# First version of a raw Bass sandwich block (layernorm, attention, layernorm, ternary gated FFN) with split float32r matmuls and hand-written semaphores on all engines

A Trainium2 kernel in raw Bass, reviewed for correctness before it was run.

## The reference

~~~python
import numpy as np
import jax
import jax.numpy as jnp
def _softmax(x, axis=-1):
    return jax.nn.softmax(x, axis=axis)
def _gelu(x):
    return jax.nn.gelu(x, approximate=True)
def _silu(x):
    return jax.nn.silu(x)
def _sigmoid(x):
    return jax.nn.sigmoid(x)
def _layernorm(x, axis=-1, eps=1e-05):
    m = jnp.mean(x, axis=axis, keepdims=True)
    v = jnp.var(x, axis=axis, keepdims=True)
    return (x - m) / jnp.sqrt(v + eps)
def _scatter_add(tgt, idx, src, axis=0):
    return tgt.at[idx].add(src)
def _segment_sum(src, seg, n):
    return jax.ops.segment_sum(src, seg, n)
kernel_name = 'mk_sandwich_d1_jaxref_r8_614a85'
def setup_inputs(seed: int=0):
    np.random.seed(seed)
    _w = jnp.asarray
    def _L0_attn_setup():
        import jax, jax.numpy as jnp
        import numpy as np
        DIM = 128
        key = jax.random.key(seed)
        kx, kw = jax.random.split(key)
        x = jax.random.normal(kx, (4, 256, DIM), dtype=jnp.float32)
        W_qkv = jax.random.normal(kw, (3 * DIM, DIM), dtype=jnp.float32) * DIM ** (-0.5)
        return {'x': x, 'W_qkv': W_qkv}
    _L0_attn_in = _L0_attn_setup()
    def _L0_ffn_setup():
        import jax, jax.numpy as jnp
        import numpy as np
        D_IN, D_HID = (128, 512)
        def _ternary(key, shape):
            return jax.random.randint(key, shape, -1, 2).astype(jnp.float32)
        def _tlin(x, w, s):
            return jnp.einsum('bsi,oi->bso', x, w) * s
        key = jax.random.key(seed)
        ks = jax.random.split(key, 12)
        inv = lambda fan: 1.0 / np.sqrt(fan).astype(np.float32)
        return {'x': jax.random.normal(ks[0], (4, 256, D_IN), dtype=jnp.float32), 'w1_w': _ternary(ks[1], (D_HID, D_IN)), 'w1_s': jax.random.uniform(ks[2], (D_HID,), dtype=jnp.float32) * inv(D_IN), 'w2_w': _ternary(ks[3], (D_HID, D_IN)), 'w2_s': jax.random.uniform(ks[4], (D_HID,), dtype=jnp.float32) * inv(D_IN), 'h1_w': _ternary(ks[5], (D_HID, D_HID)), 'h1_s': jax.random.uniform(ks[6], (D_HID,), dtype=jnp.float32) * inv(D_HID), 'h2_w': _ternary(ks[7], (D_HID, D_HID)), 'h2_s': jax.random.uniform(ks[8], (D_HID,), dtype=jnp.float32) * inv(D_HID), 'w3_w': _ternary(ks[9], (D_IN, D_HID)), 'w3_s': jax.random.uniform(ks[10], (D_IN,), dtype=jnp.float32) * inv(D_HID)}
    _L0_ffn_in = _L0_ffn_setup()
    _d = {'L0_attn_x': _L0_attn_in['x'], 'L0_attn_W_qkv': _L0_attn_in['W_qkv'], 'L0_ffn_w1_w': _L0_ffn_in['w1_w'], 'L0_ffn_w1_s': _L0_ffn_in['w1_s'], 'L0_ffn_w2_w': _L0_ffn_in['w2_w'], 'L0_ffn_w2_s': _L0_ffn_in['w2_s'], 'L0_ffn_h1_w': _L0_ffn_in['h1_w'], 'L0_ffn_h1_s': _L0_ffn_in['h1_s'], 'L0_ffn_h2_w': _L0_ffn_in['h2_w'], 'L0_ffn_h2_s': _L0_ffn_in['h2_s'], 'L0_ffn_w3_w': _L0_ffn_in['w3_w'], 'L0_ffn_w3_s': _L0_ffn_in['w3_s']}
    _x0 = _d['L0_attn_x']
    _d['L0_attn_x'] = jax.random.normal(jax.random.fold_in(jax.random.key(seed), 1), (8, 256, 128), dtype=_x0.dtype)
    del _x0
    return _d
def reference(L0_attn_x, L0_attn_W_qkv, L0_ffn_w1_w, L0_ffn_w1_s, L0_ffn_w2_w, L0_ffn_w2_s, L0_ffn_h1_w, L0_ffn_h1_s, L0_ffn_h2_w, L0_ffn_h2_s, L0_ffn_w3_w, L0_ffn_w3_s):
    def _L0_attn_ref(x, W_qkv):
        import jax, jax.numpy as jnp
        import numpy as np
        DIM = 128
        qkv = jnp.einsum('bnd,ed->bne', x, W_qkv)
        B, N, _ = qkv.shape
        qkv = qkv.reshape(B, N, 3, DIM).transpose(2, 0, 1, 3)
        q, k, v = (qkv[0], qkv[1], qkv[2])
        scale = DIM ** (-0.5)
        attn = jnp.einsum('bnd,bmd->bnm', q * scale, k)
        attn = jax.nn.softmax(attn, axis=-1)
        out = jnp.einsum('bnm,bmd->bnd', attn, v)
        return out
    def _L0_ffn_ref(x, w1_w, w1_s, w2_w, w2_s, h1_w, h1_s, h2_w, h2_s, w3_w, w3_s):
        import jax, jax.numpy as jnp
        import numpy as np
        D_IN, D_HID = (128, 512)
        def _ternary(key, shape):
            return jax.random.randint(key, shape, -1, 2).astype(jnp.float32)
        def _tlin(x, w, s):
            return jnp.einsum('bsi,oi->bso', x, w) * s
        h = jax.nn.silu(_tlin(x, w1_w, w1_s)) * _tlin(x, w2_w, w2_s)
        h = jax.nn.gelu(_tlin(h, h1_w, h1_s), approximate=False)
        h = jax.nn.gelu(_tlin(h, h2_w, h2_s), approximate=False)
        return _tlin(h, w3_w, w3_s)
    x = L0_attn_x
    x = x + _layernorm(_L0_attn_ref(_layernorm(x, axis=-1), L0_attn_W_qkv), axis=-1)
    x = x + _layernorm(_L0_ffn_ref(_layernorm(x, axis=-1), L0_ffn_w1_w, L0_ffn_w1_s, L0_ffn_w2_w, L0_ffn_w2_s, L0_ffn_h1_w, L0_ffn_h1_s, L0_ffn_h2_w, L0_ffn_h2_s, L0_ffn_w3_w, L0_ffn_w3_s), axis=-1)
    return x
_drawn_inputs = setup_inputs
def setup_inputs(seed=0):
    import zlib
    import numpy as np
    out = dict(_drawn_inputs(seed))
    spreads = {}
    factors = {}
    for name, (base, spread) in spreads.items():
        noise = np.random.default_rng([zlib.crc32(name.encode()), seed]).standard_normal(out[name].shape)
        drawn = base * np.exp(spread * noise) if base else spread * noise
        out[name] = jnp.asarray(drawn.astype(out[name].dtype))
    for name, factor in factors.items():
        out[name] = (out[name] * factor).astype(out[name].dtype)
    return out
~~~

## The kernel

A first version; none has passed the check yet.

The kernel computes the whole layer for 2048 tokens in four blocks of 512, with all weights resident in SBUF. Every large product runs as three float32r matmuls over hi and lo parts, so it keeps near-fp32 accuracy. Wq and Wk are folded into one matrix, the softmax division is absorbed into the next layernorm through `eps_s2`, and mean shifts are deferred to the final bias `y_shift`. The front of later blocks is interleaved with the FFN of the current one, using eight fixed PSUM banks and counted semaphores.

~~~python
from contextlib import ExitStack
import numpy as np
import concourse.bass as bass
from concourse import mybir
P = 128
BATCHES, SEQ, D = 8, 256, 128
HID = 512
TILES = BATCHES * SEQ // P
TB = 4
TOK = TB * P
BLOCKS = TILES // TB
KT = HID // P
EPS = 1e-5
SCALE = float(D) ** -0.5
S_W1, S_W2, S_H1, S_H2, S_W3 = 0, KT, 2 * KT, 3 * KT, 4 * KT
N_SCALES = 4 * KT + 1
def sandwich_kernel(nc, x, w_attn, w12, h1, h2, w3, scales, out):
    f32, f32r = mybir.dt.float32, mybir.dt.float32r
    ACT, ALU = mybir.ActivationFunctionType, mybir.AluOpType
    AX = mybir.AxisListType.X
    x_view = x.rearrange("g (p j) d -> p g (j d)", j=2)
    out_view = out.rearrange("g (p j) d -> p g (j d)", j=2)
    ctx = ExitStack()
    with ctx:
        def sb(name, shape, dt=f32):
            return ctx.enter_context(nc.sbuf_tensor(name, shape, dt))
        def bank(name):
            return ctx.enter_context(nc.psum_tensor(name, [P, 512], f32))
        def sem(name):
            return ctx.enter_context(nc.semaphore(name))
        wa_raw = sb("wa_raw", [P, 3 * D])
        w12_raw = sb("w12_raw", [P, 2 * HID])
        h1_raw, h2_raw = sb("h1_raw", [P, KT, HID]), sb("h2_raw", [P, KT, HID])
        w3_raw = sb("w3_raw", [P, KT * D])
        sc = sb("sc", [P, N_SCALES])
        qk = sb("qk", [P, D])
        qk_hi, qk_lo = sb("qk_hi", [P, D], f32r), sb("qk_lo", [P, D], f32r)
        wv_hi, wv_lo = sb("wv_hi", [P, D], f32r), sb("wv_lo", [P, D], f32r)
        w12_hi, w12_lo = sb("w12_hi", [P, 2 * HID], f32r), sb("w12_lo", [P, 2 * HID], f32r)
        h1_hi, h1_lo = sb("h1_hi", [P, KT, HID], f32r), sb("h1_lo", [P, KT, HID], f32r)
        h2_hi, h2_lo = sb("h2_hi", [P, KT, HID], f32r), sb("h2_lo", [P, KT, HID], f32r)
        w3_hi, w3_lo = sb("w3_hi", [P, KT * D], f32r), sb("w3_lo", [P, KT * D], f32r)
        ident = sb("ident", [P, P])
        minus_half = sb("minus_half", [P, TB])
        xs = sb("xs", [P, TILES, D])
        x1 = sb("x1", [P, TILES, D])
        outs = sb("outs", [P, TILES, D])
        xn = sb("xn", [P, TB, D])
        xn2 = sb("xn2", [P, TB, D])
        probs = sb("probs", [P, TB, SEQ])
        y_n = sb("y_n", [P, TB, D])
        v_hi, v_lo = sb("v_hi", [P, TB, D], f32r), sb("v_lo", [P, TB, D], f32r)
        stats = sb("stats", [P, 4, TB, 6])
        mv = sb("mv", [P, 4, TB, 2])
        ve = sb("ve", [P, 4, TB])
        rstd = sb("rstd", [P, 4, TB])
        neg_max = sb("neg_max", [P, TB])
        sums = sb("sums", [P, TB])
        eps_s2 = sb("eps_s2", [P, TB])
        o_shift = sb("o_shift", [P, TILES])
        y_shift = sb("y_shift", [P, TB])
        LN_X, LN_O, LN_X1, LN_Y = range(4)
        xT_hi, xT_lo = sb("xT_hi", [P, TOK], f32r), sb("xT_lo", [P, TOK], f32r)
        gT_hi, gT_lo = sb("gT_hi", [P, TOK], f32r), sb("gT_lo", [P, TOK], f32r)
        pT_hi, pT_lo = sb("pT_hi", [P, 2, TOK], f32r), sb("pT_lo", [P, 2, TOK], f32r)
        x2T_hi, x2T_lo = sb("x2T_hi", [P, TOK], f32r), sb("x2T_lo", [P, TOK], f32r)
        silu1 = sb("silu1", [P, 2, TOK])
        act_full = sb("act_full", [P, 4, TOK])
        a1_hi, a1_lo = sb("a1_hi", [P, KT, TOK], f32r), sb("a1_lo", [P, KT, TOK], f32r)
        a2_hi, a2_lo = sb("a2_hi", [P, KT, TOK], f32r), sb("a2_lo", [P, KT, TOK], f32r)
        a3_hi, a3_lo = sb("a3_hi", [P, KT, TOK], f32r), sb("a3_lo", [P, KT, TOK], f32r)
        yT = sb("yT", [P, TOK])
        F = [bank(f"F{i}") for i in range(4)]
        A = [bank(f"A{i}") for i in range(4)]
        x_loaded = [sem(f"x_loaded{b}") for b in range(BLOCKS)]
        wa_loaded, w12_loaded, sc_loaded = sem("wa_loaded"), sem("w12_loaded"), sem("sc_loaded")
        h1_loaded, h2_loaded, w3_loaded = sem("h1_loaded"), sem("h2_loaded"), sem("w3_loaded")
        zeroed, ident_ready = sem("zeroed"), sem("ident_ready")
        qk_summed, qk_copied, qk_split, qk_ready = sem("qk_summed"), sem("qk_copied"), sem("qk_split"), sem("qk_ready")
        wv_split, wv_ready = sem("wv_split"), sem("wv_ready")
        w12_split, w12_ready = sem("w12_split"), sem("w12_ready")
        h1_split, h1_ready = sem("h1_split"), sem("h1_ready")
        h2_split, h2_ready = sem("h2_split"), sem("h2_ready")
        w3_split, w3_ready = sem("w3_split"), sem("w3_ready")
        chain = sem("vector_chain")
        var_ready = [sem(f"var_ready{i}") for i in range(4)]
        rstd_ready = [sem(f"rstd_ready{i}") for i in range(4)]
        xn_ready, xT_in_psum, xT_hi_ready, xT_ready = sem("xn_ready"), sem("xT_in_psum"), sem("xT_hi_ready"), sem("xT_ready")
        gT_in_psum, gT_hi_ready, gT_ready = sem("gT_in_psum"), sem("gT_hi_ready"), sem("gT_ready")
        v_in_psum, v_hi_ready, v_ready = sem("v_in_psum"), sem("v_hi_ready"), sem("v_ready")
        scores_ready, max_ready, probs_ready, sums_ready = sem("scores_ready"), sem("max_ready"), sem("probs_ready"), sem("sums_ready")
        pT_in_psum, pT_hi_ready, pT_ready = sem("pT_in_psum"), sem("pT_hi_ready"), sem("pT_ready")
        o_in_psum, x1_ready, xn2_ready = sem("o_in_psum"), sem("x1_ready"), sem("xn2_ready")
        x2T_in_psum, x2T_hi_ready, x2T_ready = sem("x2T_in_psum"), sem("x2T_hi_ready"), sem("x2T_ready")
        up_in_psum, silu_ready, a1_full, a1_hi_ready, a1_ready = sem("up_in_psum"), sem("silu_ready"), sem("a1_full"), sem("a1_hi_ready"), sem("a1_ready")
        h1_in_psum, a2_full, a2_hi_ready, a2_ready = sem("h1_in_psum"), sem("a2_full"), sem("a2_hi_ready"), sem("a2_ready")
        h2_in_psum, a3_full, a3_hi_ready, a3_ready = sem("h2_in_psum"), sem("a3_full"), sem("a3_hi_ready"), sem("a3_ready")
        yT_in_psum, yT_ready, y_in_psum = sem("yT_in_psum"), sem("yT_ready"), sem("y_in_psum")
        y_shift_ready, yn_ready, out_ready, out_stored = sem("y_shift_ready"), sem("yn_ready"), sem("out_ready"), sem("out_stored")
        block = ctx.enter_context(nc.Block())
        @block.sync
        def _(sp):
            def load_x(b):
                sp.dma_start(xs[:, TB * b:TB * (b + 1), :].rearrange("p (g j) d -> p g (j d)", j=2),
                             x_view[:, 2 * b:2 * b + 2, :]).then_inc(x_loaded[b], 16)
            load_x(0)
            sp.dma_start(wa_raw[:, :], w_attn).then_inc(wa_loaded, 16)
            load_x(1)
            sp.dma_start(w12_raw[:, :], w12).then_inc(w12_loaded, 16)
            sp.dma_start(sc[:, :], scales).then_inc(sc_loaded, 16)
            sp.dma_start(h1_raw[:, :, :], h1.rearrange("(k p) o -> p k o", p=P)).then_inc(h1_loaded, 16)
            load_x(2)
            sp.dma_start(h2_raw[:, :, :], h2.rearrange("(k p) o -> p k o", p=P)).then_inc(h2_loaded, 16)
            load_x(3)
            sp.dma_start(w3_raw[:, :], w3).then_inc(w3_loaded, 16)
            for b in range(BLOCKS):
                sp.wait_ge(out_ready, b + 1)
                sp.dma_start(out_view[:, 2 * b:2 * b + 2, :],
                             outs[:, TB * b:TB * (b + 1), :].rearrange("p (g j) d -> p g (j d)", j=2)).then_inc(out_stored, 16)
            sp.wait_ge(out_stored, 16 * BLOCKS)
        @block.gpsimd
        def _(pool):
            nc.gpsimd.memset(ident[:, :], 0.0).then_inc(zeroed, 1)
            nc.gpsimd.memset(minus_half[:, :], -0.5).then_inc(zeroed, 1)
            pool.wait_ge(zeroed, 2)
            nc.gpsimd.affine_select(out=ident[:, :], in_=ident[:, :], compare_op=ALU.not_equal, fill=1.0, base=0,
                                    pattern=[[-1, P]], channel_multiplier=1).then_inc(ident_ready, 1)
            def rsqrt(ln, b):
                pool.wait_ge(var_ready[ln], b + 1)
                nc.gpsimd.tensor_tensor(rstd[:, ln, :], ve[:, ln, :], minus_half[:, :], ALU.pow).then_inc(rstd_ready[ln], 1)
            def split_weights(raw, hi, loaded, split):
                pool.wait_ge(loaded, 16)
                nc.gpsimd.tensor_copy(hi, raw).then_inc(split, 1)
            def hi_part(b, o, full, dst, full_sem, hi_sem, used_sem, uses):
                if b > 0 and o == 0:
                    pool.wait_ge(used_sem, uses * b)
                pool.wait_ge(full_sem, KT * b + o + 1)
                nc.gpsimd.tensor_copy(dst[:, o, :], full).then_inc(hi_sem, 1)
            def last_add(b):
                pool.wait_ge(yn_ready, TB * (b + 1))
                pool.wait_ge(x1_ready, b + 1)
                nc.gpsimd.tensor_tensor(outs[:, TB * b:TB * (b + 1), :], y_n[:, :, :],
                                        x1[:, TB * b:TB * (b + 1), :], ALU.add).then_inc(out_ready, 1)
            rsqrt(LN_X, 0)
            rsqrt(LN_X, 1)
            for k in range(KT):
                split_weights(h1_raw[:, k, :], h1_hi[:, k, :], h1_loaded, h1_split)
            rsqrt(LN_O, 0)
            rsqrt(LN_X1, 0)
            for k in range(KT):
                split_weights(h2_raw[:, k, :], h2_hi[:, k, :], h2_loaded, h2_split)
            split_weights(w3_raw[:, :], w3_hi[:, :], w3_loaded, w3_split)
            for o in range(KT):
                hi_part(0, o, act_full[:, o, :], a1_hi, a1_full, a1_hi_ready, h1_in_psum, KT)
            for b in range(BLOCKS):
                for o in range(2):
                    hi_part(b, o, act_full[:, o, :], a2_hi, a2_full, a2_hi_ready, h2_in_psum, KT)
                if b + 1 < BLOCKS:
                    rsqrt(LN_O, b + 1)
                    rsqrt(LN_X1, b + 1)
                for o in range(2, KT):
                    hi_part(b, o, act_full[:, o, :], a2_hi, a2_full, a2_hi_ready, h2_in_psum, KT)
                if b + 2 < BLOCKS:
                    rsqrt(LN_X, b + 2)
                for o in range(KT):
                    hi_part(b, o, act_full[:, o, :], a3_hi, a3_full, a3_hi_ready, yT_in_psum, 1)
                if b + 1 < BLOCKS:
                    for o in range(KT):
                        hi_part(b + 1, o, act_full[:, o, :], a1_hi, a1_full, a1_hi_ready, h1_in_psum, KT)
                rsqrt(LN_Y, b)
                last_add(b)
        @block.scalar
        def _(act):
            def hi_from_psum(dst, src, ready, n, done):
                act.wait_ge(ready, n)
                nc.scalar.activation(dst, src, ACT.Copy).then_inc(done, 1)
            def exps(b):
                for t in range(TB):
                    g, j = divmod(t, 2)
                    if j == 0:
                        act.wait_ge(max_ready, 2 * b + g + 1)
                    if b > 0 and t == 0:
                        act.wait_ge(pT_in_psum, 2 * b)
                        act.wait_ge(x1_ready, b)
                    nc.scalar.activation(probs[:, t, :], S_BANK[g][:, j * SEQ:(j + 1) * SEQ], ACT.Exp,
                                         bias=neg_max[:, t:t + 1], accum_out=sums[:, t:t + 1]).then_inc(probs_ready, 1)
            def front(b, part):
                if part == 0:
                    if b > 0:
                        act.wait_ge(scores_ready, 2 * b)
                    hi_from_psum(xT_hi[:, :], A[0][:, :], xT_in_psum, b + 1, xT_hi_ready)
                else:
                    hi_from_psum(gT_hi[:, :], A[1][:, :], gT_in_psum, b + 1, gT_hi_ready)
                    if b > 0:
                        act.wait_ge(o_in_psum, b)
                    hi_from_psum(v_hi[:, :, :], A[2][:, :], v_in_psum, b + 1, v_hi_ready)
            def probs_hi(b):
                for g in range(2):
                    if b > 0 and g == 0:
                        act.wait_ge(o_in_psum, b)
                    hi_from_psum(pT_hi[:, g, :], PT_BANK[g][:, :], pT_in_psum, 2 * b + g + 1, pT_hi_ready)
            def x2T(b):
                if b > 0:
                    act.wait_ge(up_in_psum, KT * b)
                hi_from_psum(x2T_hi[:, :], A[3][:, :], x2T_in_psum, b + 1, x2T_hi_ready)
            def silus(b):
                for o in range(KT):
                    act.wait_ge(up_in_psum, KT * b + o + 1)
                    if KT * b + o >= 2:
                        act.wait_ge(a1_full, KT * b + o - 1)
                    nc.scalar.activation(silu1[:, o % 2, :], F[2 * (o % 2)][:, :], ACT.Silu,
                                         scale=sc[:, S_W1 + o:S_W1 + o + 1]).then_inc(silu_ready, 1)
            def gelu(b, o, first_scale, in_psum, slot_free, done):
                act.wait_ge(in_psum, KT * b + o + 1)
                act.wait_ge(slot_free, KT * b + o + 1)
                nc.scalar.activation(act_full[:, o, :], F[o][:, :], ACT.Gelu,
                                     scale=sc[:, first_scale + o:first_scale + o + 1]).then_inc(done, 1)
            def finish(b):
                act.wait_ge(yT_in_psum, b + 1)
                if b > 0:
                    act.wait_ge(y_in_psum, b)
                nc.scalar.activation(yT[:, :], A[1][:, :], ACT.Copy, scale=sc[:, S_W3:S_W3 + 1]).then_inc(yT_ready, 1)
                act.wait_ge(y_shift_ready, b + 1)
                if b > 0:
                    act.wait_ge(out_ready, b)
                for t in range(TB):
                    nc.scalar.activation(y_n[:, t, :], A[2][:, t * D:(t + 1) * D], ACT.Identity,
                                         bias=y_shift[:, t:t + 1], scale=rstd[:, LN_Y, t:t + 1]).then_inc(yn_ready, 1)
            S_BANK = (A[3], A[0])
            PT_BANK = (A[3], A[1])
            act.wait_ge(qk_summed, 1)
            nc.scalar.activation(qk[:, :], F[0][:, 0:D], ACT.Copy, scale=SCALE).then_inc(qk_copied, 1)
            act.wait_ge(w12_loaded, 16)
            nc.scalar.activation(w12_hi[:, :], w12_raw[:, :], ACT.Copy).then_inc(w12_split, 1)
            act.wait_ge(sc_loaded, 16)
            front(0, 0)
            front(0, 1)
            exps(0)
            probs_hi(0)
            x2T(0)
            front(1, 0)
            front(1, 1)
            silus(0)
            for b in range(BLOCKS):
                if b + 1 < BLOCKS:
                    exps(b + 1)
                    probs_hi(b + 1)
                for o in range(KT):
                    gelu(b, o, S_H1, h1_in_psum, a1_ready, a2_full)
                if b + 1 < BLOCKS:
                    x2T(b + 1)
                gelu(b, 0, S_H2, h2_in_psum, a2_ready, a3_full)
                if b + 2 < BLOCKS:
                    front(b + 2, 0)
                gelu(b, 1, S_H2, h2_in_psum, a2_ready, a3_full)
                if b + 2 < BLOCKS:
                    front(b + 2, 1)
                gelu(b, 2, S_H2, h2_in_psum, a2_ready, a3_full)
                gelu(b, 3, S_H2, h2_in_psum, a2_ready, a3_full)
                if b + 1 < BLOCKS:
                    silus(b + 1)
                finish(b)
        @block.vector
        def _(dve):
            links = [0]
            def link(ins):
                links[0] += 1
                ins.then_inc(chain, 1)
                dve.wait_ge(chain, links[0])
            def lo_part(dst, full, hi, hi_sem, n, done):
                dve.wait_ge(hi_sem, n)
                nc.vector.tensor_tensor(dst, full, hi.bitcast(f32), ALU.subtract).then_inc(done, 1)
            def statistics(ln, tiles):
                for t in range(TB):
                    last = nc.vector.bn_stats(stats[:, ln, t, :], tiles(t))
                link(last)
                for t in range(TB):
                    last = nc.vector.bn_aggr(mv[:, ln, t, :], stats[:, ln, t, :])
                link(last)
            def x_norm(b):
                if b > 0:
                    dve.wait_ge(xT_in_psum, b)
                dve.wait_ge(x_loaded[b], 16)
                statistics(LN_X, lambda t: xs[:, TB * b + t, :])
                nc.vector.tensor_scalar(ve[:, LN_X, :], mv[:, LN_X, :, 1], EPS, None, ALU.add).then_inc(var_ready[LN_X], 1)
                normalise(b, LN_X, lambda t: xs[:, TB * b + t, :], xn, xn_ready)
            def normalise(b, ln, src, dst, done):
                dve.wait_ge(rstd_ready[ln], b + 1)
                for t in range(TB):
                    nc.vector.tensor_scalar(dst[:, t, :], src(t), mv[:, ln, t, 0:1], rstd[:, ln, t:t + 1],
                                            ALU.subtract, ALU.mult).then_inc(done, 1)
            def maxima(b):
                for g, s in enumerate((A[3], A[0])):
                    dve.wait_ge(scores_ready, 2 * b + g + 1)
                    if b > 0 and g == 0:
                        dve.wait_ge(probs_ready, TB * b)
                    nc.vector.tensor_reduce(neg_max[:, 2 * g:2 * g + 2], s[:, :].rearrange("p (j m) -> p j m", j=2),
                                            AX, ALU.max, negate=True).then_inc(max_ready, 1)
            def xT_part(b):
                lo_part(xT_lo[:, :], A[0][:, :], xT_hi[:, :], xT_hi_ready, b + 1, xT_ready)
            def gv_part(b):
                lo_part(gT_lo[:, :], A[1][:, :], gT_hi[:, :], gT_hi_ready, b + 1, gT_ready)
                lo_part(v_lo[:, :, :], A[2][:, :].rearrange("p (t d) -> p t d", t=TB), v_hi[:, :, :], v_hi_ready, b + 1, v_ready)
            def probs_lo(b):
                dve.wait_ge(probs_ready, TB * (b + 1))
                nc.vector.scalar_tensor_tensor(eps_s2[:, :], sums[:, :], EPS, sums[:, :], ALU.mult, ALU.mult).then_inc(sums_ready, 1)
                for g, s in enumerate((A[3], A[1])):
                    lo_part(pT_lo[:, g, :], s[:, :], pT_hi[:, g, :], pT_hi_ready, 2 * b + g + 1, pT_ready)
            def attention_out(b):
                dve.wait_ge(o_in_psum, b + 1)
                o = lambda t: A[2][:, t * D:(t + 1) * D]
                statistics(LN_O, o)
                dve.wait_ge(sums_ready, b + 1)
                nc.vector.tensor_tensor(ve[:, LN_O, :], mv[:, LN_O, :, 1], eps_s2[:, :], ALU.add).then_inc(var_ready[LN_O], 1)
                dve.wait_ge(rstd_ready[LN_O], b + 1)
                for t in range(TB):
                    last = nc.vector.scalar_tensor_tensor(x1[:, TB * b + t, :], o(t), rstd[:, LN_O, t:t + 1], xs[:, TB * b + t, :],
                                                          ALU.mult, ALU.add)
                last.then_inc(x1_ready, 1)
                nc.vector.tensor_tensor(o_shift[:, TB * b:TB * (b + 1)], mv[:, LN_O, :, 0], rstd[:, LN_O, :], ALU.mult)
                dve.wait_ge(x1_ready, b + 1)
                x1t = lambda t: x1[:, TB * b + t, :]
                statistics(LN_X1, x1t)
                nc.vector.tensor_scalar(ve[:, LN_X1, :], mv[:, LN_X1, :, 1], EPS, None, ALU.add).then_inc(var_ready[LN_X1], 1)
                if b > 0:
                    dve.wait_ge(x2T_in_psum, b)
                normalise(b, LN_X1, x1t, xn2, xn2_ready)
            def x2T_part(b):
                lo_part(x2T_lo[:, :], A[3][:, :], x2T_hi[:, :], x2T_hi_ready, b + 1, x2T_ready)
            def gated(b, o):
                dve.wait_ge(silu_ready, KT * b + o + 1)
                nc.vector.scalar_tensor_tensor(act_full[:, o, :], F[2 * (o % 2) + 1][:, :], sc[:, S_W2 + o:S_W2 + o + 1],
                                               silu1[:, o % 2, :], ALU.mult, ALU.mult).then_inc(a1_full, 1)
            def act_lo(b, o, dst, hi, hi_sem, done):
                lo_part(dst[:, o, :], act_full[:, o, :], hi[:, o, :], hi_sem, KT * b + o + 1, done)
            def gates(b):
                gated(b, 0)
                for o in range(1, KT):
                    gated(b, o)
                    act_lo(b, o - 1, a1_lo, a1_hi, a1_hi_ready, a1_ready)
                act_lo(b, KT - 1, a1_lo, a1_hi, a1_hi_ready, a1_ready)
            def y_norm(b):
                dve.wait_ge(y_in_psum, b + 1)
                if b > 0:
                    dve.wait_ge(yn_ready, TB * b)
                statistics(LN_Y, lambda t: A[2][:, t * D:(t + 1) * D])
                nc.vector.tensor_scalar(ve[:, LN_Y, :], mv[:, LN_Y, :, 1], EPS, None, ALU.add).then_inc(var_ready[LN_Y], 1)
                dve.wait_ge(rstd_ready[LN_Y], b + 1)
                link(nc.vector.tensor_tensor(y_shift[:, :], mv[:, LN_Y, :, 0], rstd[:, LN_Y, :], ALU.mult))
                nc.vector.scalar_tensor_tensor(y_shift[:, :], y_shift[:, :], -1.0, o_shift[:, TB * b:TB * (b + 1)],
                                               ALU.mult, ALU.subtract).then_inc(y_shift_ready, 1)
            def weights_lo(dst, raw, hi, split, n, done):
                lo_part(dst, raw, hi, split, n, done)
            dve.wait_ge(wa_loaded, 16)
            nc.vector.tensor_copy(wv_hi[:, :], wa_raw[:, 2 * D:3 * D]).then_inc(wv_split, 1)
            lo_part(wv_lo[:, :], wa_raw[:, 2 * D:3 * D], wv_hi[:, :], wv_split, 1, wv_ready)
            x_norm(0)
            dve.wait_ge(qk_copied, 1)
            nc.vector.tensor_copy(qk_hi[:, :], qk[:, :]).then_inc(qk_split, 1)
            lo_part(qk_lo[:, :], qk[:, :], qk_hi[:, :], qk_split, 1, qk_ready)
            xT_part(0)
            gv_part(0)
            maxima(0)
            x_norm(1)
            lo_part(w12_lo[:, :], w12_raw[:, :], w12_hi[:, :], w12_split, 1, w12_ready)
            probs_lo(0)
            for k in range(KT):
                lo_part(h1_lo[:, k, :], h1_raw[:, k, :], h1_hi[:, k, :], h1_split, k + 1, h1_ready)
            attention_out(0)
            x2T_part(0)
            xT_part(1)
            gv_part(1)
            maxima(1)
            gates(0)
            for k in range(KT):
                lo_part(h2_lo[:, k, :], h2_raw[:, k, :], h2_hi[:, k, :], h2_split, k + 1, h2_ready)
            lo_part(w3_lo[:, :], w3_raw[:, :], w3_hi[:, :], w3_split, 1, w3_ready)
            for b in range(BLOCKS):
                if b + 1 < BLOCKS:
                    probs_lo(b + 1)
                act_lo(b, 0, a2_lo, a2_hi, a2_hi_ready, a2_ready)
                act_lo(b, 1, a2_lo, a2_hi, a2_hi_ready, a2_ready)
                if b + 1 < BLOCKS:
                    attention_out(b + 1)
                act_lo(b, 2, a2_lo, a2_hi, a2_hi_ready, a2_ready)
                act_lo(b, 3, a2_lo, a2_hi, a2_hi_ready, a2_ready)
                if b + 1 < BLOCKS:
                    x2T_part(b + 1)
                if b + 2 < BLOCKS:
                    x_norm(b + 2)
                act_lo(b, 0, a3_lo, a3_hi, a3_hi_ready, a3_ready)
                if b + 2 < BLOCKS:
                    xT_part(b + 2)
                act_lo(b, 1, a3_lo, a3_hi, a3_hi_ready, a3_ready)
                if b + 2 < BLOCKS:
                    gv_part(b + 2)
                act_lo(b, 2, a3_lo, a3_hi, a3_hi_ready, a3_ready)
                if b + 2 < BLOCKS:
                    maxima(b + 2)
                act_lo(b, 3, a3_lo, a3_hi, a3_hi_ready, a3_ready)
                if b + 1 < BLOCKS:
                    gates(b + 1)
                y_norm(b)
        @block.tensor
        def _(pe):
            def product(out, terms):
                last = None
                for n, (w_hi, w_lo, x_hi, x_lo) in enumerate(terms):
                    for m, (w, v) in enumerate(((w_hi, x_hi), (w_hi, x_lo), (w_lo, x_hi))):
                        last = nc.tensor.matmul(out, w, v, start=(n == 0 and m == 0), stop=(n == len(terms) - 1 and m == 2))
                return last
            def front_transposes(b):
                pe.wait_ge(xn_ready, TB * (b + 1))
                if b > 0:
                    pe.wait_ge(probs_ready, TB * b)
                for t in range(TB):
                    last = nc.tensor.transpose(A[0][:, t * P:(t + 1) * P], xn[:, t, :], ident[:, :])
                last.then_inc(xT_in_psum, 1)
            def front_projections(b):
                pe.wait_ge(xT_ready, b + 1)
                if b > 0:
                    pe.wait_ge(pT_ready, 2 * b)
                else:
                    pe.wait_ge(qk_ready, 1)
                    pe.wait_ge(wv_ready, 1)
                product(A[1][:, :], [(qk_hi[:, :], qk_lo[:, :], xT_hi[:, :], xT_lo[:, :])]).then_inc(gT_in_psum, 1)
                if b > 0:
                    pe.wait_ge(x1_ready, b)
                for t in range(TB):
                    c = slice(t * P, (t + 1) * P)
                    last = product(A[2][:, c], [(xT_hi[:, c], xT_lo[:, c], wv_hi[:, :], wv_lo[:, :])])
                last.then_inc(v_in_psum, 1)
            def front_scores(b):
                pe.wait_ge(gT_ready, b + 1)
                if b > 0:
                    pe.wait_ge(x2T_ready, b)
                for g, s in enumerate((A[3], A[0])):
                    keys = slice(g * SEQ, (g + 1) * SEQ)
                    for j in range(2):
                        c = slice((2 * g + j) * P, (2 * g + j + 1) * P)
                        last = product(s[:, j * SEQ:(j + 1) * SEQ], [(gT_hi[:, c], gT_lo[:, c], xT_hi[:, keys], xT_lo[:, keys])])
                    last.then_inc(scores_ready, 1)
            def probs_transposes(b):
                for g, s in enumerate((A[3], A[1])):
                    pe.wait_ge(probs_ready, TB * b + 2 * g + 2)
                    if g == 0:
                        pe.wait_ge(ident_ready, 1)
                    elif b >= 2:
                        pe.wait_ge(yT_ready, b - 1)
                    elif b == 0:
                        pe.wait_ge(gT_ready, 1)
                    for h in range(2):
                        for j in range(2):
                            c = (2 * h + j) * P
                            last = nc.tensor.transpose(s[:, c:c + P], probs[:, 2 * g + j, h * P:(h + 1) * P], ident[:, :])
                    last.then_inc(pT_in_psum, 1)
            def attend(b):
                pe.wait_ge(v_ready, b + 1)
                if b >= 2:
                    pe.wait_ge(yn_ready, TB * (b - 1))
                for t in range(TB):
                    g, j = divmod(t, 2)
                    if j == 0:
                        pe.wait_ge(pT_ready, 2 * b + g + 1)
                    last = product(A[2][:, t * D:(t + 1) * D],
                                   [(pT_hi[:, g, (2 * h + j) * P:(2 * h + j + 1) * P], pT_lo[:, g, (2 * h + j) * P:(2 * h + j + 1) * P],
                                     v_hi[:, 2 * g + h, :], v_lo[:, 2 * g + h, :]) for h in range(2)])
                last.then_inc(o_in_psum, 1)
            def x2_transposes(b):
                pe.wait_ge(pT_ready, 2 * b + 1)
                pe.wait_ge(xn2_ready, TB * (b + 1))
                for t in range(TB):
                    last = nc.tensor.transpose(A[3][:, t * P:(t + 1) * P], xn2[:, t, :], ident[:, :])
                last.then_inc(x2T_in_psum, 1)
            def up(b):
                pe.wait_ge(x2T_ready, b + 1)
                if b == 0:
                    pe.wait_ge(w12_ready, 1)
                for o in range(KT):
                    if o >= 2:
                        pe.wait_ge(a1_full, KT * b + o - 1)
                    elif b > 0:
                        pe.wait_ge(a3_full, KT * (b - 1) + 2 * o + 2)
                    for m in range(2):
                        c = slice(m * HID + o * P, m * HID + (o + 1) * P)
                        last = product(F[2 * (o % 2) + m][:, :], [(w12_hi[:, c], w12_lo[:, c], x2T_hi[:, :], x2T_lo[:, :])])
                    last.then_inc(up_in_psum, 1)
            def hidden(b, o, w_hi, w_lo, x_hi, x_lo, x_sem, w_sem, bank_sem, bank_n, done):
                if b == 0 and o == 0:
                    pe.wait_ge(w_sem, KT)
                pe.wait_ge(bank_sem, bank_n)
                if o == 0:
                    pe.wait_ge(x_sem, KT * (b + 1))
                c = slice(o * P, (o + 1) * P)
                product(F[o][:, :], [(w_hi[:, k, c], w_lo[:, k, c], x_hi[:, k, :], x_lo[:, k, :]) for k in range(KT)]).then_inc(done, 1)
            def down(b):
                pe.wait_ge(a3_ready, KT * (b + 1))
                if b == 0:
                    pe.wait_ge(w3_ready, 1)
                pe.wait_ge(gT_ready, min(b + 3, BLOCKS))
                product(A[1][:, :], [(w3_hi[:, k * D:(k + 1) * D], w3_lo[:, k * D:(k + 1) * D], a3_hi[:, k, :], a3_lo[:, k, :])
                                     for k in range(KT)]).then_inc(yT_in_psum, 1)
            def y_transposes(b):
                pe.wait_ge(yT_ready, b + 1)
                pe.wait_ge(v_ready, min(b + 3, BLOCKS))
                for t in range(TB):
                    last = nc.tensor.transpose(A[2][:, t * P:(t + 1) * P], yT[:, t * P:(t + 1) * P], ident[:, :])
                last.then_inc(y_in_psum, 1)
            def h1_layer(b, o):
                hidden(b, o, h1_hi, h1_lo, a1_hi, a1_lo, a1_ready, h1_ready, a1_full, KT * b + 3 + o // 2, h1_in_psum)
            def h2_layer(b, o):
                hidden(b, o, h2_hi, h2_lo, a2_hi, a2_lo, a2_ready, h2_ready, a2_full, KT * b + o + 1, h2_in_psum)
            pe.wait_ge(wa_loaded, 16)
            nc.tensor.matmul(F[0][:, 0:D], wa_raw[:, 0:D], wa_raw[:, D:2 * D], start=True, stop=True).then_inc(qk_summed, 1)
            pe.wait_ge(ident_ready, 1)
            front_transposes(0)
            front_projections(0)
            front_scores(0)
            probs_transposes(0)
            attend(0)
            x2_transposes(0)
            front_transposes(1)
            front_projections(1)
            front_scores(1)
            pe.wait_ge(qk_copied, 1)
            up(0)
            for b in range(BLOCKS):
                h1_layer(b, 0)
                if b + 1 < BLOCKS:
                    probs_transposes(b + 1)
                h1_layer(b, 1)
                if b + 1 < BLOCKS:
                    attend(b + 1)
                h1_layer(b, 2)
                h1_layer(b, 3)
                if b + 1 < BLOCKS:
                    x2_transposes(b + 1)
                h2_layer(b, 0)
                if b + 2 < BLOCKS:
                    front_transposes(b + 2)
                h2_layer(b, 1)
                if b + 2 < BLOCKS:
                    front_projections(b + 2)
                h2_layer(b, 2)
                if b + 2 < BLOCKS:
                    front_scores(b + 2)
                h2_layer(b, 3)
                if b + 1 < BLOCKS:
                    up(b + 1)
                down(b)
                y_transposes(b)
def kernel(**inputs):
    import concourse.bacc as bacc
    from concourse.bass_utils import run_bass_kernel_spmd
    a = {name: np.asarray(value) for name, value in inputs.items()}
    w_qkv = a["L0_attn_W_qkv"]
    arrays = {
        "x": a["L0_attn_x"],
        "w_attn": np.concatenate([w_qkv[:D], w_qkv[D:2 * D], w_qkv[2 * D:].T], axis=1),
        "w12": np.concatenate([a["L0_ffn_w1_w"].T, a["L0_ffn_w2_w"].T], axis=1),
        "h1": a["L0_ffn_h1_w"].T,
        "h2": a["L0_ffn_h2_w"].T,
        "w3": a["L0_ffn_w3_w"].T.reshape(KT, P, D).transpose(1, 0, 2).reshape(P, KT * D),
        "scales": np.concatenate([a["L0_ffn_" + n].reshape(-1, P) for n in ("w1_s", "w2_s", "h1_s", "h2_s", "w3_s")]).T,
    }
    arrays = {name: np.ascontiguousarray(value) for name, value in arrays.items()}
    nc = bacc.Bacc("TRN2", target_bir_lowering=False, num_devices=1)
    args = [nc.dram_tensor(name, v.shape, mybir.dt.from_np(v.dtype), kind="ExternalInput").ap() for name, v in arrays.items()]
    out = nc.dram_tensor("out", (BATCHES, SEQ, D), mybir.dt.float32, kind="ExternalOutput").ap()
    sandwich_kernel(nc, *args, out)
    result = run_bass_kernel_spmd(nc, [arrays], core_ids=[0])
    return result.results[0]["out"]
~~~

## The check

The check is the build for the chip, then a run in the instruction-level simulator with its race detector on. The run must end, and the outputs must be finite and agree with the reference within bounds. The ways it can end:

A. it passes
B. a data race: two accesses to the same memory (SBUF, PSUM or DRAM) that nothing orders, a PSUM bank conflict among them
C. a semaphore race: a wait that different increments can meet, or an increment or clear that is not ordered with a wait and can change what the wait sees
D. deadlock or hang: instructions wait on each other for ever, whether the build finds the cycle, the simulator stops, or the run times out
E. NaN or inf turns up in an output or on the way
F. wrong values: finite, but they differ from the reference by more than the check allows
G. a read of memory that was never written or still holds another tile's data, or an access out of bounds
H. the build refuses the kernel: no space, an operand or instruction that the hardware rules do not allow, or a check of the builder such as low-precision accumulation
I. the chip stops the program with an error

## The review, before the run

**PSUM bank reuse (highest risk)**

- A[0] holds xT, then scores g=1. `front_transposes(b)` waits `probs_ready, TB * b`. The scores follow `xT_ready, b + 1`. Safe.
- A[3] holds scores g=0, pT g=0, then x2T. The guards are `x2T_ready, b`, `probs_ready` 4b+2 and `pT_ready, 2 * b + 1`. Safe.
- A[1] holds gT, pT g=1, then yT.
  - `probs_transposes(b)` waits `yT_ready, b - 1` for b>=2. For b=1, `front_scores(1)` has already waited gT_ready 2.
  - `down(2)` has no newer gT, but `attend(3)` has waited pT_ready 8.
  - `down(3)` overwrites yT(2), and `y_transposes(2)` has waited yT_ready 3.
- A[2] holds v, o, then y, and its tail orderings are implicit.
  - `y_transposes(2)` overwrites o(3) with no x1_ready wait. However, `x2_transposes(3)` waited xn2_ready 16, which DVE raises after its last read of o(3).
  - `y_transposes(3)` overwrites y(2). Its yT_ready 4 comes from ACT after the `y_n` reads of block 2, and those follow DVE's statistics through `y_shift_ready`.
- F pairs: `up` waits a1_full KT*b+o-1 for o>=2, and a3_full KT*(b-1)+2o+2 for o<2. `h1_layer` waits KT*b+3+o//2 and `h2_layer` waits a2_full KT*b+o+1. F[0] after the qk product is guarded by `qk_copied`.
- ACT and DVE never read one bank together. Every lo part waits for its hi semaphore, and the exps of a bank follow its maxima.
- Accumulation groups sharing a bank run one after another, so a start flag cannot spoil an open sum.

**SBUF reuse**

- xT and gT: scores_ready 2b is waited by ACT directly and by DVE in the previous `maxima`.
- v and pT: o_in_psum b on both writers.
- x2T: up_in_psum KT*b on ACT, reaching DVE through `x2T_hi_ready`.
- act_full: gelu waits a1_ready or a2_ready KT*b+o+1. `gates(b+1)` follows `act_lo(b, 3, a3_lo…)`.
- a1, a2, a3: Pool waits for the consumer's count at o==0, and DVE inherits it through the hi semaphore.
- probs, sums, neg_max: guarded by pT_in_psum, x1_ready and probs_ready. y_n, yT, y_shift: guarded by out_ready, y_in_psum and yn_ready.
- DVE read-after-write goes through `link`, `sums_ready`, `x1_ready`, `wv_split` or `qk_split`, and for `act_full` between `gated` and the a1 lo parts through `a1_hi_ready`. The Trainium skill's VectorE page reports stale reads between consecutive DVE operations without such waits.

**Progress**

- Walking iteration 0, Pool runs a2_hi 0–1, rsqrt LN_O and LN_X1, a2_hi 2–3, rsqrt LN_X, then the a3_hi parts. This matches DVE's order.
- ACT's exps and probs_hi need only h1(0,0) and `probs_transposes(1)`, not a gelu.
- `finish(b)` needs `down(b)`, which follows `up(b+1)`. That in turn needs `x2T_ready`, `a3_full` from the second-layer gelus, and silus and gates. No cycle was found, and iterations 2 and 3 drop paired work on every engine.
- Output DMAs share `out_stored`, but the only wait is for the full 64.

**Space, layout, numerics**

- SBUF is about 191 KiB per partition, under the roughly 208 KiB the skill's SBUF page gives as usable. All eight PSUM banks are used, with about 78 semaphores.
- Keys and queries share the (j, p) order, so pT chunk 2h+j pairs with `v_hi[:, 2 * g + h, :]`.
- Deferred softmax: var + eps·s² is algebraically exact. Deferred shift: −mean_y·rstd − o_shift is right.
- The Gelu is the exact form, as the reference asks. Scale columns 0, 4, 8, 12 and 16 match the concatenation.

**Least trust**

- The place is `hi_from_psum(v_hi[:, :, :], A[2][:, :], …)`. Its output is [128,4,128] and its input [128,512], while the matching lo part rearranges A[2]. Element counts and order agree, so only a strict shape check in the builder would object.
- `ALU.pow` in a GpSimd tensor_tensor, Copy with a pointer scale, and float32r writes from three engines are further build risks.

A 0.58, B 0.08, C 0.02, D 0.04, E 0.02, F 0.08, G 0.02, H 0.15, I 0.01
Forecast: A

## The result

The version failed with a data race.

~~~text
RaceCondition: Single-core race (core 0)
WRITE(act_full) without proper synchronization with prior op READ(act_full) which is DVE instruction #277, but this WRITE is only synchronized with DVE instructions through #276.
Prior Instruction I-964 : DVE TensorTensor wait:S[a3_hi_ready]>=9 out=[dt.float32r@a3_lo_set:[[2048, 128], [1, 512]]] in=[dt.float32@act_full_set:[[2048, 128], [1, 512]], dt.float32@a3_hi_set:[[2048, 128], [1, 512]]] op=AluOpType.subtract  update:S[a3_ready]++1
Current Instruction I-972 : DVE TensorScalarPtr wait:S[silu_ready]>=13 out=[dt.float32@act_full_set:[[2048, 128], [1, 512]]] in=[dt.float32@F1_set:[[512, 128], [1, 512]], dt.float32@sc_set+4:[[17, 128], [1, 1]], dt.float32@silu1_set:[[1024, 128], [1, 512]]] op0=AluOpType.mult reverse0=False op1=AluOpType.mult reverse1=False apply_transpose=False is_tensor_scalar_addr=False is_scalar_tensor_tensor=True is_tensor_tensor_scan=False negate_second_output=False  update:S[a1_full]++1
~~~

## The repair

A later version passed the same check. Against the failing version:

~~~diff
--- before.py
+++ after.py
@@ -329,6 +329,8 @@
                 lo_part(x2T_lo[:, :], A[3][:, :], x2T_hi[:, :], x2T_hi_ready, b + 1, x2T_ready)
             def gated(b, o):
                 dve.wait_ge(silu_ready, KT * b + o + 1)
+                if b > 0:
+                    dve.wait_ge(a3_ready, KT * (b - 1) + o + 1)
                 nc.vector.scalar_tensor_tensor(act_full[:, o, :], F[2 * (o % 2) + 1][:, :], sc[:, S_W2 + o:S_W2 + o + 1],
                                                silu1[:, o % 2, :], ALU.mult, ALU.mult).then_inc(a1_full, 1)
             def act_lo(b, o, dst, hi, hi_sem, done):
~~~

## Why

**Which accesses the message names.** Both are on the Vector engine.

- The read waits `a3_hi_ready` >= 9. In `act_lo` the count is `KT * b + o + 1` with KT = 4, so b = 2 and o = 0. It is `act_lo(2, 0, a3_lo, a3_hi, a3_hi_ready, a3_ready)`, which reads `act_full[:, 0, :]`.
- The write waits `silu_ready` >= 13, so b = 3 and o = 0. It is `gated(3, 0)`, which writes the same slice.

This is a write after a read on one engine. Code order puts the read first, but the detector wants a semaphore path from the read's completion to the write.

**What the write waited on.** `gated` has one wait, `dve.wait_ge(silu_ready, KT * b + o + 1)`.

1. `silu_ready` 13 comes from ACT after `up_in_psum` 13.
2. The PE raises that in `up(3)`, after `pe.wait_ge(x2T_ready, b + 1)`, which is `x2T_ready` 4.
3. `x2T_ready` 4 is raised by the subtract in `x2T_part(3)`.

In loop trip 2 of the vector program, `x2T_part(3)` is the last DVE instruction before `act_lo(2, 0, …a3…)`, because `x_norm(b + 2)` is skipped there. That matches "only synchronized with DVE instructions through #276" against a read at #277.

The other waits on this path do not help. `up(3)` also waits `a3_full`, but ACT raises that when it writes `act_full`, before the DVE reads it. `a3_ready` is what the read raises, and its PE consumer `down(2)` comes after `up(3)`.

**Why only the last block.** In trips 0 and 1 the front of block b+2 happens to supply the order.

- `gv_part(b + 2)` raises `gT_ready` after `act_lo(b, 0, …a3…)` and `act_lo(b, 1, …a3…)`.
- `front_scores(b + 2)` waits for `gT_ready`.
- `maxima(b + 2)` then waits for `scores_ready`, before `gates(b + 1)`.

In trip 2 the test `b + 2 < BLOCKS` is false, so the chain is absent.

By the same trace, `gated(3, 1)` is also open against `act_lo(2, 1, …a3…)`. Its silu waits `up_in_psum` >= 14, which leads back to the same `x2T_ready` 4, and `a1_full` >= 12, a count reached in block 2. The run printed only the first report, so this second one is derived. For o = 2 and 3 the silu waits `a1_full` 13 and 14, raised by `gated(3, 0)` and `gated(3, 1)`. Both follow all the a3 reads in DVE order, so those two writes are covered.

**The repair.** These two lines are the whole diff:

`if b > 0:`
`dve.wait_ge(a3_ready, KT * (b - 1) + o + 1)`

For b = 3, o = 0 the count is 9. `a3_ready` is raised only by the DVE's a3 subtracts, in code order, so the ninth increment belongs to `act_lo(2, 0, …)`. The write now waits for completion of the very read it overwrites. For o = 1 the count is 10, which closes the second place.

This is a real ordering on the right event. It adds no cycle, because every increment it needs precedes it in the DVE's own stream. By the trace above, the wait is redundant in blocks 1 and 2 and for o = 2 and 3. The later version passed with these lines.

The evidence does not settle whether any value was wrong in the failing run, since the detector stopped it.

## On a chip

Harm on a chip looks unlikely: three further DVE subtracts, each with its own Pool wait, stand between the read and the write, and the Trainium skill's VectorE page describes a pipeline drain between consecutive operations. That page measures stale data only for a same-engine read after a write, and reports that one intervening DVE operation removed it. It measures nothing for a write in one instruction after a read in an earlier one, and no chip run is shown.

## The review in hindsight

The review looked at the right buffer and closed it on code order alone: "`gates(b+1)` follows `act_lo(b, 3, a3_lo…)`". It assumed that a later DVE instruction is ordered after an earlier DVE read of the same bytes.

Its other same-engine line, "DVE read-after-write goes through `link`, `sums_ready`, `x1_ready`, `wv_split` or `qk_split`", covered only one direction. Writes after reads on the DVE got no such check.

The code itself gave warning. The kernel puts waits on the DVE's own semaphores elsewhere, for example `dve.wait_ge(x1_ready, b + 1)`, while `gated` waits only on `silu_ready`. Following `silu_ready` 13 back through `up_in_psum` and `x2T_ready` 4 ends at `x2T_part(3)`, one instruction before the read.

The review also noted that "iterations 2 and 3 drop paired work on every engine", but used this only for deadlock. It traced the tail for the PSUM banks A[1] and A[2], but did not ask which orderings on `act_full` the dropped work had been supplying.

## What to carry to other kernels

In hand-synchronised code, treat a write after a read on one engine like any other hazard under the race detector: follow the writer's waits back and check that they reach the reader's completion, not just an earlier instruction of that engine. Repeat the trace for the last trips of a pipelined loop, where work under guards such as `b + 2 < BLOCKS` disappears along with the orderings it carried. Where a buffer's last reader already raises a semaphore, consider letting the next writer wait on that one directly, and check that the buffer's other readers are ordered before it and that the wait closes no cycle.
